# A change to a kernel

A Trainium2 kernel in Tile. Each change is traced through the code before it is run; then its result is given, and at the end why.

## The inputs

The reference program's inputs, by name, type and shape:

~~~text
x: float32 [2708, 512]
adj: float32 [2708, 2708]
L0_gnn_W: float32 [512, 512]
L0_gnn_b: float32 [512]
L2_gnn_W_sa: float32 [512, 512]
L2_gnn_a_sa: float32 [1, 1024]
L2_gnn_W_gcnb: float32 [512, 512]
L2_gnn_b_gcnb: float32 [512]
L2_gnn_Wa: float32 [1, 1024]
L2_gnn_ba: float32 [1]
L2_gnn_Wb: float32 [1, 1024]
L2_gnn_bb: float32 [1]
L3_gnn_weight: float32 [512, 512]
~~~

## The kernel

This version passes the check below. Parts that the changes do not touch are left out, as marked.

~~~python
from contextlib import ExitStack, contextmanager
import concourse.bass as bass
import concourse.tile as tile
from concourse import mybir
from concourse.masks import make_identity
from concourse._compat import with_exitstack
F32 = mybir.dt.float32
F32R = mybir.dt.float32r
BF16 = mybir.dt.bfloat16
F16 = mybir.dt.float16
I32 = mybir.dt.int32
AF = mybir.ActivationFunctionType
ALU = mybir.AluOpType
AX = mybir.AxisListType
PSUM = bass.MemoryType.PSUM
DRAM = bass.MemoryType.DRAM
P = 128
LN_EPS = 1e-5
HEAD_EPS = 1e-12
SUM_EPS = 1e-5
SLOPE = 0.01
MASKED = 1e30
# ... lines 23 to 26 left out
HALVES = ((0, 0), (3, 4), (3, 3), (2, 3), (2, 2), (2, 3), (2, 2), (2, 2), (2, 2), (2, 2), (2, 2),
          (2, 2), (2, 2), (1, 1), (1, 1), (1, 2), (1, 2), (1, 2), (1, 1), (1, 2), (1, 2), (0, 0))
HALF = 64
# ... lines 30 to 35 left out
def over_partitions(row: bass.AP, n: int):
    return bass.AP(tensor=row.tensor, offset=row.offset, ap=[[0, P], [1, n]])
# ... lines 38 to 56 left out
):
    nc = tc.nc
    N, D = x.shape
    KC = D // P
    NB = -(-N // P)
    W = 2 * P
    NG = -(-N // W)
    CH = 3
# ... lines 65 to 67 left out
    def rows(b: int) -> int:
        return min(P, N - b * P)
# ... lines 70 to 73 left out
    parts = [(j, min(CH, NFULL - j), P) for j in range(0, NFULL, CH)]
# ... lines 75 to 78 left out
    const = ctx.enter_context(tc.tile_pool(name="const", bufs=1))
    feat = ctx.enter_context(tc.tile_pool(name="feat", bufs=1))
    fa_ctx = ctx.enter_context(ExitStack())
    stream = ctx.enter_context(tc.tile_pool(name="stream", bufs=AHEAD + 1))
    work = ctx.enter_context(tc.tile_pool(name="work", bufs=2))
    small = ctx.enter_context(tc.tile_pool(name="small", bufs=4))
    ps_mm = ctx.enter_context(tc.tile_pool(name="ps_mm", bufs=6, space=PSUM))
# ... lines 86 to 90 left out
    ident = const.tile([P, P], F32, name="ident")
# ... lines 92 to 96 left out
    half = const.tile([P, NB], F32, name="half")
# ... lines 98 to 115 left out
    cols = const.tile([P, NB, 6], F32, name="cols")
# ... lines 117 to 136 left out
        ready = {}
        acc = {}
# ... lines 139 to 147 left out
                    b: [ps_mm.tile([P, D], F32, tag="mm", name=f"l{layer}_{n}_{b}") for n in products]
# ... lines 149 to 169 left out
        ps = ps_sm.tile([P, KC, P], dt, tag="sm", name=f"{name}p{b}")
# ... lines 171 to 177 left out
        ps = ps_mm.tile([P, D], F32, tag="mm", name=f"{name}{b}")
# ... lines 179 to 185 left out
            ps = ps_sm.tile([P, KC * P], F32, tag="sm", name=f"{name}{b0_}")
# ... lines 187 to 195 left out
        st = small.tile([P, 6], F32, tag="st", name=f"st_{name}")
        nc.vector.bn_stats(st[:m], t[:m])
        mv = small.tile([P, 2], F32, tag="mv", name=f"mv_{name}")
# ... lines 199 to 207 left out
    with tc.tile_pool(name="pre0", bufs=1) as pre:
# ... lines 209 to 227 left out
        nc.gpsimd.tensor_tensor(head, row_cnt, half, op=ALU.pow)
# ... lines 229 to 242 left out
    with tc.tile_pool(name="l1", bufs=1) as l1:
# ... lines 244 to 248 left out
            inc = l1.tile([P, CH, W], F32, tag="inc", name=f"inc{g}_{part}", bufs=PREP + 2)
# ... lines 250 to 264 left out
    with tc.tile_pool(name="l2", bufs=1) as l2:
        sl_row = l2.tile([P, N], F32, name="sl_row")
        with tc.tile_pool(name="pre2", bufs=1) as pre:
            wsa = pre.tile([P, KC, D], F32, name="wsa")
            weights(wsa, w_sa)
            wg = pre.tile([P, KC, D], F32, name="wg")
# ... lines 271 to 273 left out
            vrows = pre.tile([4 * KC, P], F32, name="vrows")
            nc.scalar.dma_start(vrows[: 2 * KC], wa.rearrange("o (c q) -> (o c) q", q=P))
            nc.scalar.dma_start(vrows[2 * KC :], wb.rearrange("o (c q) -> (o c) q", q=P))
            vec = pre.tile([P, 6, KC], F32, name="vec")
            pv = ps_sm.tile([P, KC * P], F32, tag="sm", name="pv")
# ... lines 279 to 292 left out
                pc = ps_sm.tile([P, KC * P], F32, tag="sm", name=f"pc{b}")
# ... lines 294 to 303 left out
        with tc.tile_pool(name="main2", bufs=2) as main:
# ... lines 305 to 342 left out
            def finish2(b, p_b, p_a):
                m = rows(b)
                g, ib = divmod(b, 2)
                pc = ps_sm.tile([P, KC * P], F32, tag="sm", name=f"ps2_{b}")
                for n, s in enumerate(sums[g]):
                    nc.tensor.matmul(
                        pc[:m, n : n + 1], s[:, ib * P : ib * P + m], ones, start=True, stop=True
                    )
                att = small.tile([P, 4], F32, tag="att", name=f"att{b}")
                nc.vector.tensor_scalar(att[:m, 2:3], pc[:m, 0:1], SUM_EPS, None, op0=ALU.add)
                nc.vector.reciprocal(att[:m, 2:3], att[:m, 2:3])
                nc.vector.tensor_tensor(
                    att[:m, 0:2], pc[:m, 1:3], cols[:m, b, 1:4:2], op=ALU.add
                )
                nc.scalar.activation(att[:m, 0:2], att[:m, 0:2], AF.Sigmoid)
                nc.vector.tensor_tensor(att[:m, 3:4], att[:m, 0:1], att[:m, 2:3], op=ALU.mult)
                t = work.tile([P, D], F32, tag="t", name=f"t2_{b}")
                nc.vector.tensor_scalar(t[:m], bg_row[:m], att[:m, 1:2], None, op0=ALU.mult)
                nc.vector.scalar_tensor_tensor(
                    t[:m], p_b[:m], att[:m, 1:2], t[:m], op0=ALU.mult, op1=ALU.add
                )
                nc.vector.scalar_tensor_tensor(
                    t[:m], p_a[:m], att[:m, 3:4], t[:m], op0=ALU.mult, op1=ALU.add
                )
                nc.scalar.activation(t[:m], t[:m], AF.Sigmoid)
                nc.vector.tensor_tensor(t[:m], t[:m], fb[b][:m], op=ALU.add)
                layernorm(fb[b], t, m, f"2_{b}")
            run_layer(2, ["b", "a"], prep2, finish2)
    fa_ctx.close()
    l3 = ctx.enter_context(tc.tile_pool(name="l3", bufs=1))
    xw = [l3.tile([P, D], F32R, tag=f"xw{b}", name=f"xw{b}") for b in range(NB)]
    with tc.tile_pool(name="pre3", bufs=1) as pre:
# ... lines 375 to 393 left out
        av = a[:r, :nj, :w]
        hi = l3.tile([P, CH, W], F32R, tag="hi", name=f"hi{g}_{part}", bufs=PREP + 2)
        lo = l3.tile([P, CH, W], F32R, tag="lo", name=f"lo{g}_{part}", bufs=PREP + 2)
# ... lines 397 to 412 left out
def sparse_layers(ctx, tc, x, adj, adj_t, w0_t, b0, w_sa, a_sa, w_gcnb, b_gcnb, wa, ba, wb, bb, w3_t,
                  out, over):
    nc = tc.nc
    N, D = x.shape
# ... lines 417 to 423 stand in the diff
        return tuple(range(NB)) if b == 0 else DIRECT.get(b, ())
    def tiles(b: int) -> int:
        return len(direct(b)) + ROOM[b]
    const = ctx.enter_context(tc.tile_pool(name="s_const", bufs=1))
# ... lines 428 to 435 stand in the diff
    ]
    index_of = {
        g[0]: const.tile([P, sum(ROOM[b] for b in g)], I32, tag=f"i{g[0]}", name=f"i{g[0]}")
        for g in GROUPS
    }
    at_of = {b: sum(ROOM[c] for c in g if c < b) for g in GROUPS for b in g}
    index = {
        b: index_of[g[0]][:, at_of[b] : at_of[b] + ROOM[b]] for g in GROUPS for b in g
# ... lines 444 to 450 stand in the diff
    ones = const.tile([P, 1], F32, name="s_ones")
    nc.vector.memset(ones, 1.0)
    sides = const.tile([P, 3], BF16, name="s_sides")
    nc.vector.memset(sides, 1.0)
    nc.vector.memset(sides[HALF:, 0:1], 0.0)
# ... lines 456 to 465 left out
    dia = const.tile([P, NB], F32, name="s_dia")
    dia_own = const.tile([P, NB], F32, name="s_dia_own")
    nc.vector.memset(dia_own, 0.0)
    dia_pos = const.tile([P, NB], F32, name="s_dia_pos")
# ... lines 470 to 484 stand in the diff
    @contextmanager
    def in_order():
        traced = nc.cur_bb.bb.instructions
        last = traced[-1]
# ... lines 489 to 503 left out
        r0, r1 = r[:m, 0, :n], r[:m, 1, :n]
# ... lines 505 to 507 left out
        for step_ in newton_steps(dst, v, r0, r1, n):
# ... lines 509 to 523 left out
        st = small.tile([P, 6], F32, tag="st", name=f"st_{name}")
        nc.vector.bn_stats(st[:m], t[:m])
        mv = small.tile([P, 2], F32, tag="mv", name=f"mv_{name}")
# ... lines 527 to 544 left out
    ps_mm = l01_ps.enter_context(tc.tile_pool(name="s_ps_mm", bufs=2, reuse_waits="tile", space=PSUM))
    l0_ps = ctx.enter_context(ExitStack())
    ps_t = l0_ps.enter_context(
        tc.tile_pool(name="s_ps_t", bufs=1, side="right", reuse_waits="tile", space=PSUM)
    )
    ps_s = l0_ps.enter_context(
        tc.tile_pool(name="s_ps_s", bufs=1, side="right", reuse_waits="tile", space=PSUM)
    )
    with tc.tile_pool(name="s_pre", bufs=1) as pre:
        TM = max(ROOM)
        TS = max(sum(ROOM[b] for b in g) for g in GROUPS)
# ... lines 556 to 582 left out
        zero = pre.tile([P, D], F32, tag="y", name="s_zero", bufs=3)[:, :P]
        nc.vector.memset(zero, 0.0)
        for d in (y_rows, x1_rows, x2_rows, xw_rows):
            z = zero.bitcast(F16)[:, :P] if d is xw_rows else zero
            nc.scalar.dma_start(
# ... lines 588 to 596 stand in the diff
            out=tri, in_=tri, pattern=[[1, P]], compare_op=ALU.is_gt, fill=0.0, base=0,
            channel_multiplier=-1,
# ... lines 599 to 613 left out
        nc.vector.tensor_scalar(off_dia, ident, 0.0, None, op0=ALU.is_equal)
# ... lines 615 to 618 left out
        order = pre.tile([P, TM], F32, name="s_order")
# ... lines 620 to 659 left out
        for mask in masks:
# ... lines 661 to 756 left out
            nc.vector.tensor_copy(base[:, 0, :n], search[g]["before"])
# ... lines 758 to 778 left out
            after = pre.tile([P, TA * P], BF16, tag="after", name=f"after{b0_}", bufs=1)
# ... lines 780 to 854 left out
        sum0 = ps_mm.tile([P, D], F32, tag="sum0", name="l0_0", bufs=1)
# ... lines 856 to 867 left out
            xt = pre.tile([P, KC, P], F32, tag="xt", name=f"xt0_{b}", bufs=2)
# ... lines 869 to 873 left out
            ps = ps_mm.tile([P, D], F32, tag="mm", name=f"y{b}")
# ... lines 875 to 1059 left out
        n_over = pre.tile([1, 1], F32, name="s_n_over")
        nc.vector.tensor_reduce(n_over, most, axis=AX.X, op=ALU.add)
        nc.vector.tensor_copy(over, n_over)
# ... lines 1063 to 1074 stand in the diff
        return f[j] if j else old0
    def span(b: int, i: int):
        t, (nu, nl) = i - len(direct(b)), HALVES[b]
        if 0 <= t < nu:
            return 0, HALF
        return (HALF if t >= ROOM[b] - nl else 0), rows(b)
    def runs_of(b: int, most: int):
        runs = []
        for i in range(tiles(b)):
            if runs and runs[-1][2] == span(b, i) and runs[-1][1] < most:
                i0, n, at = runs.pop()
                runs.append((i0, n + 1, at))
            else:
                runs.append((i, 1, span(b, i)))
        return runs
    def in_turns(b: int):
        kinds = {}
        for i in range(tiles(b)):
            kinds.setdefault(span(b, i), []).append(i)
        whole = kinds.pop((0, rows(b)))
        upper, lower = kinds.get((0, HALF), []), kinds.get((HALF, rows(b)), [])
        turns = []
        for k in range(max(len(upper), len(lower))):
            turns += upper[k : k + 1] + lower[k : k + 1]
        return whole + turns
    def add_tile(ps, b: int, i: int, weights, moving, order):
        r0, r1 = span(b, i)
# ... lines 1102 to 1106 left out
    sum1 = ps_mm.tile([P, D], F32, tag="sum1", name="l1_0", bufs=1)
    with tc.tile_pool(name="s_l0", bufs=10, reuse_waits="tile") as lp:
        a_row = lp.tile([P, 2, D], F32, tag="a_row", name="s_a_row", bufs=1)
        vec = lp.tile([P, 2, KC], F32, tag="vec", name="s_vec", bufs=1)
# ... lines 1111 to 1117 stand in the diff
                )
        def attention_columns(s: int):
# ... lines 1120 to 1136 stand in the diff
            neg = lp.tile([P, D], F32, tag="scr", name=f"s_neg{k}", bufs=1)
            nc.vector.tensor_scalar(neg, w3, 0.0, None, op0=ALU.is_lt)
# ... lines 1139 to 1143 left out
        def grow1(j: int):
            r = rows(j)
            inc = lp.tile([P, P], F32, tag="inc0", name=f"inc0_{j}", bufs=2)
# ... lines 1147 to 1150 left out
            nc.vector.tensor_tensor(inc[:r], inc[:r], a, op=ALU.add)
            nc.tensor.matmul(
                sum1, inc[:r], (f[j] if j else first[1])[:r, :D], start=(not grown1),
                stop=(len(grown1) == NB - 1),
            )
# ... lines 1156 to 1162 stand in the diff
        def several(*actions):
            def act():
# ... lines 1165 to 1177 left out
        for at, b in enumerate(sequence):
# ... lines 1179 to 1189 left out
                        src[i] = lp.tile([P, D], F32, tag="own", name=f"y_own{b}", bufs=1)
# ... lines 1191 to 1193 left out
                ps = ps_mm.tile([P, D], F32, tag="mm", name=f"l0_{b}")
# ... lines 1195 to 1206 left out
            nc.sync.dma_start(x1_rows[b * P : b * P + m, :], old[:m, :D])
            for step_ in between.get(at, []):
                step_()
        for b in sequence[-2:]:
# ... lines 1211 to 1269 stand in the diff
        t = work.tile([P, D], F32, tag="t", name=f"t1_{b}")
        nc.scalar.activation(t[:m], old[:m, :D], AF.Copy, scale=own1[:m, b : b + 1])
        nc.vector.scalar_tensor_tensor(
# ... lines 1273 to 1306 stand in the diff
                nd = len(direct(b))
                order_ = in_turns(b)
                src = {i: features(b, i, first[1]) for i in range(nd)}
                for i in order_:
                    if i >= nd:
# ... lines 1312 to 1322 stand in the diff
                    row = head_row[:, None, b * P + r0 : b * P + r1].to_broadcast(
                        [P, n, r1 - r0]
                    )
                    nc.vector.scalar_tensor_tensor(iv, a, 0.0, row, op0=ALU.is_gt, op1=ALU.mult)
                    nc.vector.tensor_tensor(iv, iv, a, op=ALU.add)
                    for i in range(n):
                        inc_of[i0 + i] = iv[:, i, :]
                for i in order_:
# ... lines 1331 to 1344 stand in the diff
    with tc.tile_pool(name="s_l2o", bufs=1, reuse_waits="tile") as op, \
            tc.tile_pool(name="s_l2", bufs=2, reuse_waits="tile") as lp, \
            tc.tile_pool(name="s_ps_pr", bufs=2, reuse_waits="tile", space=PSUM) as ps_pr, \
# ... lines 1348 to 1470 stand in the diff
            nc.vector.tensor_scalar(att[:m, 1:2], att[:m, 1:2], 1.0, None, op0=ALU.add)
            nc.vector.scalar_tensor_tensor(
                att[:m, 3:4], att[:m, 0:1], 1.0, att[:m, 2:3], op0=ALU.add, op1=ALU.mult
            )
            t = work.tile([P, D], F32, tag="t", name=f"t2_{b}")
            nc.vector.tensor_scalar(t[:m], bg_row[:m], att[:m, 1:2], None, op0=ALU.mult)
            for th, ps in ((t[:m, :H], pg[:m, :H]), (t[:m, H:], pc[:m, 1 : H + 1])):
                nc.vector.scalar_tensor_tensor(
# ... lines 1479 to 1485 stand in the diff
                t[:m], t[:m], 0.5, old[:m, :D], op0=ALU.mult, op1=ALU.add
            )
            layernorm(new[:m, :D], t, m, f"2_{b}", on_pool=True)
            bx = op.tile([P, D], BF16, tag="bx", name=f"bx{b}", bufs=2)
            nc.vector.tensor_scalar(bx[:m], new[:m, :D], 0.0, None, op0=ALU.is_gt)
            st["bx"] = bx
        def sign_product(b: int):
            m = rows(b)
            bx = state.pop(b)["bx"]
            tb = ps_s2.tile([P, KC, P], BF16, tag="sm", name=f"tb{b}")
            for k in range(KC):
# ... lines 1497 to 1503 stand in the diff
                )
            if b == 0:
                nc.scalar.copy(xw0, px)
            xw = op.tile([P, D], F16, tag="xw", name=f"xw{b}", bufs=2)
            nc.scalar.copy(xw[:m], px[:m])
            nc.scalar.dma_start(xw_rows[b * P : b * P + m, :], xw[:m])
        AHEAD2 = 2
# ... lines 1511 to 1542 stand in the diff
            tc.tile_pool(name="s_ps_w", bufs=1, reuse_waits="tile", space=PSUM) as ps_w, \
            tc.tile_pool(name="s_ps_3", bufs=3, reuse_waits="tile", space=PSUM) as ps_3:
# ... lines 1545 to 1548 left out
            p = lp.tile([P, 2, PW], F32R, tag="parts", name=f"p{name}", bufs=4)
# ... lines 1550 to 1569 left out
            st = small.tile([P, 6], F32, tag="st", name=f"st_3_{b}")
# ... lines 1571 to 1597 left out
        whole = [ps_w.tile([P, D], F32, tag=f"w{b}", name=f"l3_{b}") for b in range(WHOLE3)]
# ... lines 1599 to 1620 left out
        for at, b in enumerate(order3):
# ... lines 1622 to 1628 left out
            ps = ps_3.tile([P, D], F32, tag="mm", name=f"l3_{b}")
# ... lines 1630 to 1695 left out
):
# ... lines 1697 to 1717 left out
    for name, a in given.items():
        a = np.ascontiguousarray(a)
        arrays[f"in_{name}_dram"] = a
        args.append(
            nc.dram_tensor(
# ... lines 1723 to 1725 left out
    args.append(nc.dram_tensor("out_dram", x.shape, F32, kind="ExternalOutput").ap())
# ... lines 1727 to 1730 left out
~~~

## The check

Each version is built for the chip and then run in the instruction-level simulator with its race detector on. The run must end, and the outputs must be finite and agree with the reference within bounds. A version can fail by a data race, a semaphore race, a deadlock, NaN or inf, wrong values, a read of memory that it has not written, or a refusal by the build. The simulator fills memory that was never written with NaN and refuses most reads of bytes that still belong to an earlier tile. Tile gives a tile its slot at its first write; tiles of one tag take their slots in the order in which the code first writes them, while other ready work may be reordered; a deadlock over slots is found when the kernel is built.

## Change 1, to the kernel above

~~~diff
--- before.py
+++ after.py
@@ -417,7 +417,8 @@
     KC = D // P
     NB = -(-N // P)
     PAD = N
-    FW = D + 4
+    XW = 2 * D + 2
+    EXTRA = 4
     def rows(b: int) -> int:
         return min(P, N - b * P)
     def direct(b: int):
@@ -428,8 +429,8 @@
     feat = ctx.enter_context(tc.tile_pool(name="s_feat", bufs=1))
     small = ctx.enter_context(tc.tile_pool(name="s_small", bufs=4))
     dram = ctx.enter_context(tc.tile_pool(name="s_dram", bufs=1, space=DRAM))
-    f = [feat.tile([P, FW], F32, tag=f"f{b}", name=f"f{b}") for b in range(NB)]
-    f0_other = feat.tile([P, FW], F32, tag="f0_other", name="f0_other")
+    f = [feat.tile([P, D], F32, tag=f"f{b}", name=f"f{b}") for b in range(NB)]
+    f0_other = feat.tile([P, D], F32, tag="f0_other", name="f0_other")
     first = [f[0], f0_other]
     packed = [feat.tile([P, NB, P], F32, tag="a0", name="a0")] + [
         feat.tile([P, tiles(b), rows(b)], F32, tag=f"a{b}", name=f"a{b}") for b in range(1, NB)
@@ -444,7 +445,7 @@
     }
     y_rows = dram.tile([PAD + P, D], F32, tag="y_rows", name="y_rows")
     x1_rows = dram.tile([PAD + P, D], F32, tag="x1_rows", name="x1_rows")
-    x2_rows = dram.tile([PAD + P, FW], F32, tag="x2_rows", name="x2_rows")
+    x2_rows = dram.tile([PAD + P, XW], F32, tag="x2_rows", name="x2_rows")
     xw_rows = dram.tile([PAD + P, D], F16, tag="xw_rows", name="xw_rows")
     ident = const.tile([P, P], F32, name="s_ident")
     make_identity(nc, ident)
@@ -470,15 +471,13 @@
     own0 = const.tile([P, NB], F32, name="s_own0")
     own1 = const.tile([P, NB], F32, name="s_own1")
     head0_row = const.tile([P, P], F32, name="s_head0_row")
-    vl_row = const.tile([P, D], F32, name="s_vl_row")
-    for t in (*f, f0_other):
-        nc.vector.memset(t[:, D + 1 :], 0.0)
+    cols = const.tile([P, NB, EXTRA], F32, name="s_cols")
     def own_by_itself(b: int) -> bool:
         return b not in direct(b)
     def gathered(pool, dst_w: int, src, b: int, i: int, dtype=F32):
-        t = pool.tile([P, FW if dst_w > D else D], dtype, tag="xg", name=f"xg{b}_{i}")
+        t = pool.tile([P, dst_w], dtype, tag="xg", name=f"xg{b}_{i}")
         nc.gpsimd.indirect_dma_start(
-            out=t[:, :dst_w], out_offset=None, in_=src[:, :],
+            out=t, out_offset=None, in_=src[:, :],
             in_offset=bass.IndirectOffsetOnAxis(ap=index[b][:, i : i + 1], axis=0),
         )
         return t
@@ -588,9 +587,13 @@
                 d[PAD:, :D].rearrange("p (k i) -> p k i", i=P),
                 z[:, None, :].to_broadcast([P, KC, P]),
             )
-        masked = pre.tile([P, FW - D], F32, name="s_masked")
+        nc.scalar.dma_start(
+            x2_rows[PAD:, D : 2 * D].rearrange("p (k i) -> p k i", i=P),
+            zero[:, None, :].to_broadcast([P, KC, P]),
+        )
+        masked = pre.tile([P, XW - 2 * D], F32, name="s_masked")
         nc.vector.memset(masked, MASKED)
-        nc.scalar.dma_start(x2_rows[PAD:, D:], masked)
+        nc.scalar.dma_start(x2_rows[PAD:, 2 * D :], masked)
         tri = pre.tile([P, P], F32, name="s_tri")
         nc.vector.memset(tri, 1.0)
         nc.gpsimd.affine_select(
@@ -1063,12 +1066,11 @@
     l01 = ctx.enter_context(ExitStack())
     heads = l01.enter_context(tc.tile_pool(name="s_heads", bufs=1, reuse_waits="tile"))
     head_row = heads.tile([P, N], F32, name="s_head_row")
+    wsa = heads.tile([P, KC, D + EXTRA], F32, name="s_wsa")
     work = ctx.enter_context(tc.tile_pool(name="s_work", bufs=2, side="right", reuse_waits="tile"))
     w2 = ctx.enter_context(ExitStack())
     wp = w2.enter_context(tc.tile_pool(name="s_w2", bufs=1, side="right", reuse_waits="tile"))
-    wsa = wp.tile([P, KC, D], F32, name="s_wsa")
     bw = wp.tile([P, KC, D], BF16, name="s_bw")
-    vr_row = wp.tile([P, D], F32, name="s_vr_row")
     sequence = [0, 1, NB - 1, *range(2, NB - 1)]
     def features(b: int, i: int, old0):
         j = direct(b)[i]
@@ -1111,7 +1113,7 @@
         b0_row = lp.tile([P, D], F32, tag="b0_row", name="s_b0_row", bufs=1)
         nc.scalar.dma_start(b0_row, over_partitions(b0, D))
         def attention_loads():
-            nc.scalar.dma_start(wsa, w_sa.rearrange("(k p) o -> p k o", p=P))
+            nc.scalar.dma_start(wsa[:, :, :D], w_sa.rearrange("(k p) o -> p k o", p=P))
             for s in range(2):
                 nc.scalar.dma_start(
                     a_row[:, s, :], over_partitions(a_sa[0, s * D : (s + 1) * D], D)
@@ -1120,17 +1122,12 @@
             for k in range(KC):
                 scr = lp.tile([P, D], F32, tag="scr", name=f"scr{s}_{k}", bufs=1)
                 nc.vector.scalar_tensor_tensor(
-                    scr, wsa[:, k, :], 1.0, a_row[:, s, :], op0=ALU.mult, op1=ALU.mult,
+                    scr, wsa[:, k, :D], 1.0, a_row[:, s, :], op0=ALU.mult, op1=ALU.mult,
                     accum_out=vec[:, s, k : k + 1],
                 )
-        def attention_rows():
-            for s, row in enumerate((vl_row, vr_row)):
-                pv = ps_t.tile([P, KC, P], F32, tag="t", name=f"pv{s}")
-                for k in range(KC):
-                    nc.tensor.transpose(
-                        pv[:, k, :], vec[:, s, k : k + 1].to_broadcast([P, P]), ident
-                    )
-                nc.scalar.copy(row.rearrange("p (k i) -> p k i", i=P), pv)
+        def attention_sides():
+            for c, side in enumerate((1, 0)):
+                nc.vector.tensor_copy(wsa[:, :, D + c], vec[:, side, :])
         def signs(k: int):
             w3 = work.tile([P, D], F32, tag="xb", name=f"s_w3_{k}")
             nc.scalar.dma_start(w3, w3_t[k * P : (k + 1) * P, :])
@@ -1156,7 +1153,7 @@
             grown1.append(j)
         between = {
             2: [attention_loads], 4: [lambda: attention_columns(0)],
-            5: [lambda: attention_columns(1)], 6: [attention_rows],
+            5: [lambda: attention_columns(1)], 6: [attention_sides],
             8: [lambda: signs(0)], 10: [lambda: signs(1)], 12: [lambda: signs(2)],
             14: [lambda: signs(3)],
         }
@@ -1211,59 +1208,53 @@
             grow1(b)
     l0_ps.close()
     wp2 = w2.enter_context(tc.tile_pool(name="s_w22", bufs=1, side="right", reuse_waits="tile"))
-    vrows = wp2.tile([2 * KC, P], F32, name="s_vrows")
-    nc.scalar.dma_start(vrows[:KC], wa[0, :D].rearrange("(c q) -> c q", q=P))
-    nc.scalar.dma_start(vrows[KC:], wb[0, :D].rearrange("(c q) -> c q", q=P))
+    vrows = wp2.tile([2 * KC, 2, P], F32, name="s_vrows")
+    for c, lo in enumerate((D, 0)):
+        nc.scalar.dma_start(
+            vrows[:KC, c, :], wa[0, lo : lo + D].rearrange("(c q) -> c q", q=P)
+        )
+        nc.scalar.dma_start(
+            vrows[KC:, c, :], wb[0, lo : lo + D].rearrange("(c q) -> c q", q=P)
+        )
     bab = wp2.tile([P, 2], F32, name="s_bab")
     nc.scalar.dma_start(bab[:, 0:1], over_partitions(ba, 1))
     nc.scalar.dma_start(bab[:, 1:2], over_partitions(bb, 1))
-    own_row = wp2.tile([P, 2, D], F32, name="s_own_row")
-    nc.scalar.dma_start(own_row[:, 0, :], over_partitions(wa[0, D:], D))
-    nc.scalar.dma_start(own_row[:, 1, :], over_partitions(wb[0, D:], D))
     bg_row = wp2.tile([P, D], F32, name="s_bg_row")
     nc.scalar.dma_start(bg_row, over_partitions(b_gcnb, D))
-    wg = wp2.tile([P, KC, D + 2], F32, name="s_wg")
-    nc.scalar.dma_start(wg[:, :, :D], w_gcnb.rearrange("(k p) o -> p k o", p=P))
+    kept = [wp2.tile([P, D + EXTRA], F32, name=f"s_h{b}") for b in range(2)]
     l2_ps = ctx.enter_context(ExitStack())
     ps_acc = l2_ps.enter_context(
-        tc.tile_pool(name="s_ps_acc", bufs=2, side="right", reuse_waits="tile", space=PSUM)
+        tc.tile_pool(name="s_ps_acc", bufs=1, side="right", reuse_waits="tile", space=PSUM)
     )
     state = {}
     def old_new(b: int):
         return (f[b], f[b]) if b else (first[0], first[1])
     def open_block(b: int, pool, ps_pool, tag: str):
         m = rows(b)
-        old, _ = old_new(b)
         own = small.tile([P, 5], F32, tag="own", name=f"own{b}")
-        for c, row in enumerate((vl_row, own_row[:, 0, :], own_row[:, 1, :])):
-            scr = work.tile([P, D], F32, tag="xb", name=f"scr2_{b}_{c}")
-            nc.vector.scalar_tensor_tensor(
-                scr[:m], old[:m, :D], 1.0, row[:m], op0=ALU.mult, op1=ALU.mult,
-                accum_out=own[:m, c : c + 1],
-            )
-        nc.vector.tensor_tensor(own[:m, 1:3], own[:m, 1:3], bab[:m], op=ALU.add)
+        nc.vector.tensor_tensor(own[:m, 1:3], cols[:m, b, 2:4], bab[:m], op=ALU.add)
         slp = ps_pool.tile([P, KC * P], F32, tag=tag, name=f"slp{b}")
-        nc.tensor.transpose(slp[:, :m], own[:m, 0:1].to_broadcast([m, P]), ident[:m, :m])
+        nc.tensor.transpose(slp[:, :m], cols[:m, b, 1:2].to_broadcast([m, P]), ident[:m, :m])
         sl = pool.tile([P, P], F32, tag="sl", name=f"sl{b}")
         nc.vector.tensor_copy(sl[:, :m], slp[:, :m])
         esum = pool.tile([P, P], F32, tag="esum", name=f"esum{b}")
         state[b] = {"own": own, "sl": sl, "esum": esum, "src": {}, "ae": {}, "parts": []}
-    def weights_of(ev, av, sl, a, scores, name: str):
-        n = len(scores)
-        for i, score in enumerate(scores):
-            nc.scalar.activation(ev[:, i, :], sl, AF.Identity, bias=score)
-        nc.vector.scalar_tensor_tensor(ev, ev, SLOPE, ev, op0=ALU.mult, op1=ALU.max)
-        nc.vector.tensor_scalar(av, a, 0.0, MASKED, op0=ALU.is_equal, op1=ALU.mult)
-        nc.vector.tensor_tensor(ev, ev, av, op=ALU.add)
-        nc.scalar.activation(ev, ev, AF.Exp, scale=-1.0)
-    def add_products(b: int, src, ae, r: int, is_first: bool, is_last: bool, at):
-        acc = state[b]["acc"]
-        for k in range(KC):
-            nc.tensor.matmul(
-                acc[:, k, :].rearrange("p (h i) -> p h i", h=2)[:, :, at[0] : at[1]],
-                src[:r, k * P : (k + 1) * P], ae[:r],
-                start=(is_first and k % 2 == 0), stop=(is_last and k % 2 == 1),
-            )
+    banks = [0]
+    def open_sums(b: int):
+        k = banks[0] % 2
+        banks[0] += 1
+        state[b]["sums"] = [
+            ps_acc.tile([P, D], F32, tag=f"{c}{k}", name=f"{c}{b}") for c in ("e", "a")
+        ]
+    def weights_of(e, mask, parts):
+        for ev, _, sl, _, scores in parts:
+            for i, score in enumerate(scores):
+                nc.scalar.activation(ev[:, i, :], sl, AF.Identity, bias=score)
+        nc.vector.scalar_tensor_tensor(e, e, SLOPE, e, op0=ALU.mult, op1=ALU.max)
+        for _, mv, _, a, _ in parts:
+            nc.vector.tensor_scalar(mv, a, 0.0, MASKED, op0=ALU.is_equal, op1=ALU.mult)
+        nc.vector.tensor_tensor(e, e, mask, op=ALU.add)
+        nc.scalar.activation(e, e, AF.Exp, scale=-1.0)
     def finish1(b: int, ps):
         m = rows(b)
         old, new = (f[b], f[b]) if b else (first[1], first[0])
@@ -1273,34 +1264,66 @@
             t[:m], ps[:m], rdeg[:m, b : b + 1], t[:m], op0=ALU.mult, op1=ALU.add
         )
         layernorm(new[:m, :D], t, m, f"1_{b}", on_act=True)
-        nc.vector.scalar_tensor_tensor(
-            t[:m], new[:m, :D], 1.0, vr_row[:m], op0=ALU.mult, op1=ALU.mult,
-            accum_out=new[:m, D : D + 1],
-        )
-        nc.sync.dma_start(x2_rows[b * P : b * P + m, :], new[:m, :])
+        nc.sync.dma_start(x2_rows[b * P : b * P + m, :D], new[:m])
     with tc.tile_pool(name="s_l1", bufs=8, reuse_waits="tile") as lp:
-        pv = ps_mm.tile([P, D], F32, tag="mm", name="pv2")
-        nc.tensor.transpose(pv[:, : 2 * KC], vrows, ident[: 2 * KC, : 2 * KC])
-        nc.vector.tensor_copy(
-            wg[:, :, D:].rearrange("p k t -> p t k"),
-            pv[:, : 2 * KC].rearrange("p (t k) -> p t k", t=2),
-        )
-        def grow2(j: int, n: int):
-            r = rows(j)
-            st = state[0]
-            ae = lp.tile([P, 2, P], F32, tag="ae0", name=f"ae0_{j}", bufs=2)
-            av, ev = ae[:r, 0, :], ae[:r, 1, :]
-            a = packed[0][:r, j, :]
+        def gate_columns(dst, c: int, pool, tag: str):
+            pv = pool.tile([P, D], F32, tag=tag, name=f"pv2_{c}")
+            nc.tensor.transpose(pv[:, : 2 * KC], vrows[:, c, :], ident[: 2 * KC, : 2 * KC])
+            nc.vector.tensor_copy(
+                dst.rearrange("p k t -> p t k"),
+                pv[:, : 2 * KC].rearrange("p (t k) -> p t k", t=2),
+            )
+        gate_columns(wsa[:, :, D + 2 :], 0, ps_mm, "mm")
+        H = D // 2
+        hs = {}
+        def project1(j: int):
+            m = rows(j)
+            pt = ps_mm.tile([P, KC, P], F32, tag="sum0", name=f"xt1p_{j}", bufs=1)
+            for k in range(KC):
+                nc.tensor.transpose(pt[:, k, :m], f[j][:m, k * P : (k + 1) * P], ident[:m, :m])
+            xt = lp.tile([P, KC, P], F32, tag="xt1", name=f"xt1_{j}", bufs=2)
+            nc.scalar.copy(xt[:, :, :m], pt[:, :, :m])
+            p0 = ps_acc.tile([P, D], F32, tag="a1", name=f"h0_{j}")
+            p1 = ps_acc.tile([P, D], F32, tag="e1", name=f"h1_{j}")
+            for ps, w in ((p0[:m, :H], wsa[:, :, :H]), (p1[:m, : H + EXTRA], wsa[:, :, H:])):
+                for k in range(KC):
+                    nc.tensor.matmul(
+                        ps, xt[:, k, :m], w[:, k, :], start=(k == 0), stop=(k == KC - 1)
+                    )
+            h = kept[j] if j < 2 else lp.tile(
+                [P, D + EXTRA], F32, tag="h", name=f"h_{j}", bufs=4
+            )
+            nc.scalar.copy(h[:m, :H], p0[:m, :H])
+            nc.vector.tensor_copy(h[:m, H:], p1[:m, : H + EXTRA])
+            nc.sync.dma_start(x2_rows[j * P : j * P + m, D:], h[:m, : D + 2])
+            nc.vector.tensor_copy(cols[:m, j, :], h[:m, D:])
+            hs[j] = h
+        grown2 = []
+        def grow2(js):
+            r, n, st = rows(js[0]), len(js), state[0]
+            e = lp.tile([P, G2, P], F32, tag="e0", name=f"e0_{js[0]}", bufs=2)[:r, :n, :]
+            mask = lp.tile([P, G2, P], F32, tag="mask0", name=f"m0_{js[0]}", bufs=1)[:r, :n, :]
+            a = packed[0][:r, js[0] : js[0] + n, :]
             weights_of(
-                ev[:, None, :], av[:, None, :], st["sl"][:r], a[:, None, :],
-                [f[j][:r, D : D + 1]], f"0_{j}",
-            )
-            nc.scalar.copy(av, a)
-            if n:
-                nc.vector.tensor_tensor(st["esum"][:r], st["esum"][:r], ev, op=ALU.add)
-            else:
-                nc.vector.tensor_copy(st["esum"], ev)
-            add_products(0, f[j], ae, r, n == 0, n == NB - 1, (0, P))
+                e, mask, [(e, mask, st["sl"][:r], a, [cols[:r, j, 0:1] for j in js])]
+            )
+            for i in range(n):
+                if grown2 or i:
+                    nc.vector.tensor_tensor(
+                        st["esum"][:r], st["esum"][:r], e[:, i, :], op=ALU.add
+                    )
+                else:
+                    nc.vector.tensor_copy(st["esum"], e[:, i, :])
+            for i, j in enumerate(js):
+                at = dict(start=(not grown2), stop=(len(grown2) == NB - 1))
+                se, sa = st["sums"]
+                nc.tensor.matmul(se, e[:, i, :], hs.pop(j)[:r, :D], **at)
+                nc.tensor.matmul(sa, a[:, i, :], f[j][:r], **at)
+                grown2.append(j)
+        G2 = 2
+        left = [(0, 1), (NB - 1,)] + [
+            tuple(range(j, min(j + G2, NB - 1))) for j in range(2, NB - 1, G2)
+        ]
         for at, b in enumerate(sequence):
             m = rows(b)
             if b:
@@ -1312,11 +1335,11 @@
                         src[i] = gathered(lp, D, x1_rows, b, i - nd)
                 ps = ps_mm.tile([P, D], F32, tag="mm", name=f"l1_{b}")
                 inc_of = {}
-                for i0, n, (r0, r1) in runs_of(b, 4):
+                for i0, n, (r0, r1) in runs_of(b, 3):
                     a = packed[b][:, i0 : i0 + n, r0:r1]
                     half = r1 - r0 == HALF
                     inc = lp.tile(
-                        [P, 4, HALF if half else P], F32, tag=f"inc{int(half)}",
+                        [P, 3, HALF if half else P], F32, tag=f"inc{int(half)}",
                         name=f"inc{b}_{i0}", bufs=4 if half else 3,
                     )
                     iv = inc[:, :n, : r1 - r0]
@@ -1331,14 +1354,17 @@
                     add_tile(ps, b, i, inc_of[i], src[i][:, :D], order_)
             else:
                 ps = sum1
-            if at > 2:
-                grow2(sequence[at - 3], at - 3)
+            if left and left[0][-1] in sequence[: max(at - 2, 0)]:
+                grow2(left.pop(0))
             finish1(b, ps)
+            if at:
+                project1(sequence[at - 1])
             if at == 1:
                 open_block(0, wp2, ps_mm, "mm")
-                state[0]["acc"] = ps_acc.tile([P, KC, 2 * P], F32, tag="acc", name="acc0")
-        for n in range(NB - 3, NB):
-            grow2(sequence[n], n)
+                open_sums(0)
+        project1(sequence[-1])
+        for js in left:
+            grow2(js)
     l01.close()
     l01_ps.close()
     xw0 = feat.tile([P, D], F32R, tag="xw0", name="xw0")
@@ -1348,123 +1374,181 @@
             tc.tile_pool(name="s_ps_s2", bufs=2, reuse_waits="tile", space=PSUM) as ps_s2:
         ident_b = op.tile([P, P], BF16, name="s_ident_b")
         nc.vector.tensor_copy(ident_b, ident)
+        wg = op.tile([P, KC, D + 2], F32, name="s_wg")
+        nc.scalar.dma_start(wg[:, :, :D], w_gcnb.rearrange("(k p) o -> p k o", p=P))
+        gate_columns(wg[:, :, D:], 1, ps_s2, "sm")
         CH = 3
+        PAIRS = 2
         def parts_of_sums(b: int):
-            return ([None] if own_by_itself(b) else []) + runs_of(b, CH)
+            runs = runs_of(b, CH)
+            whole = [[r] for r in runs if r[2] == (0, rows(b))]
+            nd, (nu, nl) = len(direct(b)), HALVES[b]
+            halves = []
+            for k in range(0, max(nu, nl), PAIRS):
+                halves.append([
+                    (i0 + k, min(PAIRS, n - k), at)
+                    for i0, n, at in (
+                        (nd, nu, (0, HALF)), (tiles(b) - nl, nl, (HALF, rows(b)))
+                    )
+                    if n > k
+                ])
+            return whole + halves
+        def prepare_own(b: int):
+            m, own = rows(b), state[b]["own"]
+            if not own_by_itself(b):
+                return
+            nc.vector.tensor_tensor(
+                own[:m, 3:4], cols[:m, b, 1:2], cols[:m, b, 0:1], op=ALU.add
+            )
+            nc.vector.scalar_tensor_tensor(
+                own[:m, 3:4], own[:m, 3:4], SLOPE, own[:m, 3:4], op0=ALU.mult, op1=ALU.max
+            )
+            nc.scalar.activation(own[:m, 3:4], own[:m, 3:4], AF.Exp, scale=-1.0)
+            nc.vector.scalar_tensor_tensor(
+                own[:m, 4:5], dia_own[:m, b : b + 1], 0.0, own[:m, 3:4],
+                op0=ALU.not_equal, op1=ALU.mult,
+            )
+            h = lp.tile([P, D], F32, tag="h_own", name=f"h_own{b}", bufs=1)
+            nc.sync.dma_start(h[:m], x2_rows[b * P : b * P + m, D : 2 * D])
+            state[b]["h"] = h
         def prepare(b: int, c: int):
-            m = rows(b)
             st = state[b]
-            sl, esum = st["sl"], st["esum"]
-            run = st["parts"][c]
-            if run is None:
-                own = st["own"]
-                ae = lp.tile([P, 2, P], F32, tag="aeo", name=f"aeo{b}", bufs=2)
-                nc.vector.tensor_tensor(
-                    own[:m, 3:4], own[:m, 0:1], f[b][:m, D : D + 1], op=ALU.add
-                )
-                nc.vector.scalar_tensor_tensor(
-                    own[:m, 3:4], own[:m, 3:4], SLOPE, own[:m, 3:4], op0=ALU.mult, op1=ALU.max
-                )
-                nc.scalar.activation(own[:m, 3:4], own[:m, 3:4], AF.Exp, scale=-1.0)
-                nc.vector.scalar_tensor_tensor(
-                    own[:m, 4:5], dia_own[:m, b : b + 1], 0.0, own[:m, 3:4],
-                    op0=ALU.not_equal, op1=ALU.mult,
-                )
-                nc.scalar.activation(
-                    ae[:m, 0, :m], ident[:m, :m], AF.Copy, scale=dia_own[:m, b : b + 1]
-                )
-                if m < P:
-                    nc.vector.memset(esum, 0.0)
-                nc.scalar.activation(esum[:m, :m], ident[:m, :m], AF.Copy, scale=own[:m, 4:5])
-                nc.scalar.copy(ae[:m, 1, :m], esum[:m, :m])
-                st["ae"][c] = ae
-                return
-            i0, n, (r0, r1) = run
+            sl, esum, part = st["sl"], st["esum"], st["parts"][c]
             nd = len(direct(b))
-            for i in range(i0, i0 + n):
-                if i < nd:
-                    st["src"][i] = features(b, i, first[0])
+            width = sum(n * (r1 - r0) for _, n, (r0, r1) in part)
+            e_all = lp.tile([P, CH * P], F32, tag="ae", name=f"ae{b}_{c}", bufs=3)[:, :width]
+            mask = lp.tile([P, CH * P], F32, tag="mask", name=f"mask{b}_{c}", bufs=1)[:, :width]
+            views, at = [], 0
+            for i0, n, (r0, r1) in part:
+                scores = []
+                for i in range(i0, i0 + n):
+                    if i < nd:
+                        j = direct(b)[i]
+                        st["src"][i] = (f[j], kept[j])
+                        scores.append(cols[:, j, 0:1])
+                    else:
+                        g = gathered_2(b, i - nd)
+                        st["src"][i] = (g[:, :D], g[:, D : 2 * D])
+                        scores.append(g[:, 2 * D : 2 * D + 1])
+                w = r1 - r0
+                views.append((
+                    e_all[:, at : at + n * w].rearrange("p (t i) -> p t i", t=n),
+                    mask[:, at : at + n * w].rearrange("p (t i) -> p t i", t=n),
+                    sl[:, r0:r1], packed[b][:, i0 : i0 + n, r0:r1], scores,
+                ))
+                at += n * w
+            weights_of(e_all, mask, views)
+            for (i0, n, (r0, r1)), (ev, *_) in zip(part, views):
+                for i in range(n):
+                    st["ae"][i0 + i] = ev[:, i, :]
+                if c == 0:
+                    nc.vector.tensor_reduce(
+                        esum[:, r0:r1, None], ev.rearrange("p t i -> p i t"), axis=AX.X,
+                        op=ALU.add,
+                    )
+                elif n == 1:
+                    nc.vector.tensor_tensor(
+                        esum[:, r0:r1], esum[:, r0:r1], ev[:, 0, :], op=ALU.add
+                    )
                 else:
-                    st["src"][i] = gathered_2(b, i - nd)
-            a = packed[b][:, i0 : i0 + n, r0:r1]
-            ae = lp.tile([P, CH * 2 * P], F32, tag="ae", name=f"ae{b}_{i0}", bufs=3)
-            ae = ae[:, : n * 2 * (r1 - r0)].rearrange("p (t h i) -> p t h i", t=n, h=2)
-            av, ev = ae[:, :, 0, :], ae[:, :, 1, :]
-            weights_of(
-                ev, av, sl[:, r0:r1], a, [st["src"][i][:, D : D + 1] for i in range(i0, i0 + n)],
-                f"{b}_{i0}",
-            )
-            nc.vector.tensor_copy(av, a)
-            if c == 0:
-                nc.vector.tensor_reduce(
-                    esum[:, :m, None], ev.rearrange("p t i -> p i t"), axis=AX.X, op=ALU.add
-                )
-            elif n == 1:
-                nc.vector.tensor_tensor(
-                    esum[:, r0:r1], esum[:, r0:r1], ev[:, 0, :], op=ALU.add
-                )
-            else:
-                part = lp.tile([P, P], F32, tag="part", name=f"part{b}_{i0}")
-                nc.vector.tensor_reduce(
-                    part[:, r0:r1, None], ev.rearrange("p t i -> p i t"), axis=AX.X, op=ALU.add
-                )
-                nc.vector.tensor_tensor(
-                    esum[:, r0:r1], esum[:, r0:r1], part[:, r0:r1], op=ALU.add
-                )
-            st["ae"][c] = ae
+                    some = lp.tile([P, P], F32, tag="part", name=f"part{b}_{i0}")
+                    nc.vector.tensor_reduce(
+                        some[:, r0:r1, None], ev.rearrange("p t i -> p i t"), axis=AX.X,
+                        op=ALU.add,
+                    )
+                    nc.vector.tensor_tensor(
+                        esum[:, r0:r1], esum[:, r0:r1], some[:, r0:r1], op=ALU.add
+                    )
         def gathered_2(b: int, t: int):
-            g = lp.tile([P, FW], F32, tag="xg", name=f"xg2_{b}_{t}", bufs=7)
+            g = lp.tile([P, XW], F32, tag="xg", name=f"xg2_{b}_{t}", bufs=7)
             nc.gpsimd.indirect_dma_start(
                 out=g, out_offset=None, in_=x2_rows[:, :],
                 in_offset=bass.IndirectOffsetOnAxis(ap=index[b][:, t : t + 1], axis=0),
             )
             return g
         def accumulate(b: int, c: int):
-            m = rows(b)
             st = state[b]
             if c == 0:
-                st["acc"] = ps_acc.tile([P, KC, 2 * P], F32, tag="acc", name=f"acc{b}")
-            ae, run = st["ae"].pop(c), st["parts"][c]
-            last = c == len(st["parts"]) - 1
-            if run is None:
-                add_products(b, f[b], ae[:, :, :m], m, True, last, (0, m))
-                return
-            i0, n, at = run
-            for i in range(n):
-                add_products(
-                    b, st["src"][i0 + i], ae[:, i], P, c == 0 and i == 0, last and i == n - 1, at
-                )
-        H = D // 2
+                open_sums(b)
+            order = in_turns(b)
+            part = st["parts"][c]
+            mine = {i for i0, n, _ in part for i in range(i0, i0 + n)}
+            todo = [i for i in order if i in mine]
+            def products(i: int, which: str):
+                xv, hv = st["src"][i]
+                r0, r1 = span(b, i)
+                ps, weights, moving = (
+                    (st["sums"][0], st["ae"][i], hv[:, :D]) if which == "e"
+                    else (st["sums"][1], packed[b][:, i, r0:r1], xv)
+                )
+                nc.tensor.matmul(
+                    ps[r0:r1], weights, moving, start=(i == order[0]),
+                    stop=all(span(b, k) != (r0, r1) for k in order[order.index(i) + 1 :])
+                    and (r1 - r0 == HALF or all(span(b, k) == (r0, r1) for k in order)),
+                )
+            while todo:
+                i = todo.pop(0)
+                products(i, "e")
+                if todo and span(b, i)[1] == HALF and span(b, todo[0])[0] == HALF:
+                    k = todo.pop(0)
+                    products(k, "a")
+                    products(i, "a")
+                    products(k, "e")
+                else:
+                    products(i, "a")
+        def take_sums(b: int):
+            m, st = rows(b), state[b]
+            x_ = old_new(b)[0]
+            t = lp.tile([P, D], F32, tag="sum_a", name=f"sum_a{b}", bufs=1)
+            if own_by_itself(b):
+                nc.vector.scalar_tensor_tensor(
+                    t[:m], x_[:m], dia_own[:m, b : b + 1], st["sums"][1][:m],
+                    op0=ALU.mult, op1=ALU.add,
+                )
+            else:
+                nc.scalar.copy(t[:m], st["sums"][1][:m])
+            st["a"] = t
+        def transpose2(b: int):
+            m, st = rows(b), state[b]
+            tp = ps_s2.tile([P, KC, P], F32, tag="sm", name=f"tp{b}")
+            for k in range(KC):
+                nc.tensor.transpose(
+                    tp[:, k, :m], st["a"][:m, k * P : (k + 1) * P], ident[:m, :m]
+                )
+            pt = op.tile([P, KC, P], F32, tag="pt", name=f"pt2_{b}", bufs=1)
+            nc.scalar.copy(pt[:, :, :m], tp[:, :, :m])
+            st["pt"] = pt
         def project2(b: int):
             m = rows(b)
             st = state[b]
-            acc = st["acc"]
-            pt = op.tile([P, KC, 2, P], F32, tag="pt", name=f"pt2_{b}", bufs=1)
-            for k in range(0, KC, 2):
-                nc.scalar.copy(
-                    pt[:, k : k + 2, :, :m],
-                    acc[:, k : k + 2, :].rearrange("p k (h i) -> p k h i", h=2)[:, :, :, :m],
-                )
-            pc = ps_s2.tile([P, KC * P], F32, tag="sm", name=f"pc{b}")
+            pt = st["pt"]
+            pc = ps_pr.tile([P, D], F32, tag="pr", name=f"pc{b}")
+            pg = ps_pr.tile([P, D], F32, tag="pr", name=f"pg{b}")
             nc.tensor.matmul(pc[:m, 0:1], st["esum"][:, :m], ones, start=True, stop=True)
-            ph = ps_pr.tile([P, D], F32, tag="pr", name=f"ph{b}")
-            pg = ps_pr.tile([P, D], F32, tag="pr", name=f"pg{b}")
-            for h, ps, w in (
-                (0, pg[:m, :H], wg[:, :, :H]), (0, pc[:m, 1 : H + 3], wg[:, :, H:]),
-                (1, ph[:m], wsa),
-            ):
+            for ps, w in ((pg[:m, :H], wg[:, :, :H]), (pc[:m, 1 : H + 3], wg[:, :, H:])):
                 for k in range(KC):
                     nc.tensor.matmul(
-                        ps, pt[:, k, h, :m], w[:, k, :], start=(k == 0), stop=(k == KC - 1)
-                    )
-            st.update(pc=pc, ph=ph, pg=pg)
+                        ps, pt[:, k, :m], w[:, k, :], start=(k == 0), stop=(k == KC - 1)
+                    )
+            st.update(pc=pc, pg=pg)
         def finish2(b: int):
             m = rows(b)
             st = state[b]
-            own, pc, ph, pg = st["own"], st["pc"], st["ph"], st["pg"]
+            own, pc, pg = st["own"], st["pc"], st["pg"]
             old, new = old_new(b)
             att = small.tile([P, 4], F32, tag="att", name=f"att{b}")
-            nc.vector.tensor_scalar(att[:m, 2:3], pc[:m, 0:1], SUM_EPS, None, op0=ALU.add)
+            part = st["sums"][0]
+            if own_by_itself(b):
+                u = work.tile([P, D], F32, tag="xb", name=f"u{b}")
+                nc.vector.scalar_tensor_tensor(
+                    u[:m], st["h"][:m], own[:m, 4:5], part[:m], op0=ALU.mult, op1=ALU.add
+                )
+                part = u
+                nc.vector.scalar_tensor_tensor(
+                    att[:m, 2:3], pc[:m, 0:1], SUM_EPS, own[:m, 4:5], op0=ALU.add, op1=ALU.add
+                )
+            else:
+                nc.vector.tensor_scalar(att[:m, 2:3], pc[:m, 0:1], SUM_EPS, None, op0=ALU.add)
             nc.vector.reciprocal(att[:m, 2:3], att[:m, 2:3])
             nc.vector.tensor_tensor(att[:m, 0:2], pc[:m, H + 1 : H + 3], own[:m, 1:3], op=ALU.add)
             nc.scalar.activation(att[:m, 0:2], att[:m, 0:2], AF.Tanh, scale=0.5)
@@ -1479,7 +1563,7 @@
                     th, ps, att[:m, 1:2], th, op0=ALU.mult, op1=ALU.add
                 )
             nc.vector.scalar_tensor_tensor(
-                t[:m], ph[:m], att[:m, 3:4], t[:m], op0=ALU.mult, op1=ALU.add
+                t[:m], part[:m], att[:m, 3:4], t[:m], op0=ALU.mult, op1=ALU.add
             )
             nc.scalar.activation(t[:m], t[:m], AF.Tanh, scale=0.25)
             nc.vector.scalar_tensor_tensor(
@@ -1497,7 +1581,7 @@
                 nc.tensor.transpose(tb[:, k, :m], bx[:m, k * P : (k + 1) * P], ident_b[:m, :m])
             xt = op.tile([P, KC, P], BF16, tag="xt3", name=f"xt3_{b}", bufs=2)
             nc.scalar.copy(xt[:, :, :m], tb[:, :, :m])
-            px = ps_pr.tile([P, D], F32, tag="pr", name=f"px{b}")
+            px = ps_s2.tile([P, D], F32, tag="sm", name=f"px{b}")
             for k in range(KC):
                 nc.tensor.matmul(
                     px[:m], xt[:, k, :m], bw[:, k, :], start=(k == 0), stop=(k == KC - 1)
@@ -1511,32 +1595,40 @@
         def open_and_list(b: int):
             open_block(b, lp, ps_s2, "sm")
             state[b]["parts"] = parts_of_sums(b)
+            prepare_own(b)
         order2 = sequence[1:]
         open_and_list(order2[0])
-        ready = 0
+        take_sums(0)
+        ready, two_back, back = 0, None, 0
+        def finish_back(b: int):
+            project2(b)
+            finish2(b)
         for at, b in enumerate(order2):
             nxt = order2[at + 1] if at + 1 < len(order2) else None
             if nxt:
                 open_and_list(nxt)
+            behind = [lambda b=back: transpose2(b), lambda b=back: finish_back(b)]
+            if two_back is not None:
+                behind.append(lambda b=two_back: sign_product(b))
             for c in range(len(state[b]["parts"])):
                 if c >= ready:
                     prepare(b, c)
                 accumulate(b, c)
+                if behind:
+                    behind.pop(0)()
             ready = 0
             if nxt:
                 ready = min(AHEAD2, len(state[nxt]["parts"]))
                 for c in range(ready):
                     prepare(nxt, c)
-            if at == 0:
-                project2(0)
-                finish2(0)
-            else:
-                sign_product(order2[at - 1])
-            project2(b)
-            finish2(b)
-            if at == 0:
-                sign_product(0)
-        sign_product(order2[-1])
+            for step_ in behind:
+                step_()
+            take_sums(b)
+            two_back, back = back, b
+        transpose2(back)
+        finish_back(back)
+        sign_product(two_back)
+        sign_product(back)
     l2_ps.close()
     w2.close()
     with tc.tile_pool(name="s_l3", bufs=11, reuse_waits="tile") as lp, \
~~~

### Trace

1. Hunks in order.
 - Constants: `FW` becomes `XW = 2*D+2` and `EXTRA = 4`. `f` narrows to `[P, D]` and `x2_rows` widens to XW.
 - Const: `vl_row` and the memsets of f's tail go, and `cols` comes. `gathered` allocates `[P, dst_w]`.
 - Padding rows get zero in columns D:2D and MASKED in 2D:.
 - `wsa` moves to `heads` with four extra columns. `vr_row` goes. `attention_rows` becomes `attention_sides`.
 - `vrows` gains an axis, `own_row` goes, `wg` moves to `op`, and `kept` is new. `ps_acc` becomes bufs=1 with tags e0, a0, e1, a1.
 - `open_block`, `weights_of`, `finish1`, `project1`, `grow2` and the layer-1 loop are rewritten, and inc runs shrink from 4 to 3.
 - Layer 2: parts, own term, prepare, accumulate, take_sums, transpose2, project2 and finish2 are rewritten, and `px` moves to "sm".
 - The layer-2 loop is pipelined one block deeper.

2. PSUM count. HALVES has 22 entries, so NB = 22; `H + EXTRA`, the k-pairing and the one-bank tiles fit D = 512, KC = 4. Layer 1 holds mm×2, sum0, sum1 and four `ps_acc` tags: 8 banks. `l0_ps.close()` precedes `ps_acc`. Layer 2 holds four plus `ps_pr` 2 plus `ps_s2` 2, again 8, after `l01_ps.close()`. It fits exactly.

3. Who fills `wsa` before `project1`? Columns :D come from the DMA in `attention_loads`. D and D+1 come from `attention_sides`, at turn 6 after both `attention_columns`. D+2: comes from `gate_columns(wsa[:, :, D + 2 :], 0, ...)`, ahead of the loop. In `(1, 0)`, column D is the right side and D+1 the left. Gate column c=0 uses `lo = D`, the half that the removed `own_row` held, and c=1 uses lo=0 for `wg`, as the old `vrows` did. After the transpose, column t*KC+k matches `(t k)`. So cols = right, left, own gate a, own gate b, and the uses `cols[..., 0:1]`, `1:2` and `2:4` agree.

4. x2 rows. `finish1` writes `:D`; `project1` writes `D:` from `h[:m, : D + 2]`, and XW-D = D+2. A gather reads x at :D, h at D:2D and the score at 2D. The padding rows are filled for all three ranges: the loop gives :D, the new DMA D:2D, and `masked` is `[P, 2]`. No byte of a gathered row is unwritten. A padding score of 1e30 stays finite with another 1e30 added, and Exp of its negative gives 0.

5. Layer-1 schedule: is `hs[j]` always present? `grow2` needs its last j in `sequence[:at-2]`, while `sequence[:at-1]` has been projected by then.
 - at=1 projects 0 and opens block 0; at=2 projects 1; at=3 projects 21.
 - at=4 grows (0,1) and projects 2. at=5 grows (21,) and projects 3. at=6 grows nothing. at=7 grows (2,3).
 - at=21 grows (16,17) and projects 19. After the loop 20 is projected, then (18,19) and (20,) grow.
 - All 22 are grown, so `start` falls on the first and `stop` at length 21.

 Live "h" tiles peak at three (4,5,6, and 18,19,20) against bufs=4, with 0 and 1 in `kept`. Block 21 has its own group, so `r = rows(js[0])` is right for every group. `esum` is first copied with r = 128.

6. Do `p0`/`p1` in tags a1/e1 collide with the open sums? `banks[0]` starts at 0, so block 0 takes e0/a0. Layer 2's first block takes k=1 after the last `project1` copies. Next comes k=0, which needs block 0's readers finished: `take_sums(0)` and `finish_back(0)`, the latter emitted in iteration 0, before iteration 1's `open_sums`. In general, iteration at+1 reuses the banks of `back`, whose `finish_back` is emitted in iteration at, by `behind` or by the trailing `for step_ in behind`. No cycle.

7. Is a cycle possible over other slots?
 - `h_own` has bufs=1, yet iteration at issues nxt's load while b's h waits for `finish2(b)` in iteration at+1. The load must wait for that read. Does `finish2(b)` need the new load? No: only `finish2(nxt)` reads it, and no printed layer-2 sync transfer sits behind it that `finish2(b)` needs. The chain is linear.
 - esum, bufs=2: back, b and nxt overlap, and nxt's waits for `project2(back)`, which uses nothing of nxt even when emitted later.
 - own: three live of 4. bx: back and two_back, two of 2; `sign_product(two_back)` follows `finish_back(back)` and frees one before the next.
 - xg: two parts ahead hold at most 3 + 4 = 7 of 7, and each block's accumulates are all emitted before nxt is prepared. ae: two of 3.

8. Accumulation flags. `in_turns` puts whole tiles first and `parts_of_sums` puts whole runs first, so `order[0]` is in part 0 and its matmul starts the bank over all of `[0:rows(b)]`. The half tiles then add without a clear. The PSUM page of the Trainium skill says a start clears the bank only on the quadrants written; only one start is issued per bank, and e and a have separate banks. The half parts take `nd+k` and `tiles-nl+k`, up to 2 each: for (3,4), k=0 gives 2+2 and k=2 gives 1+2. The widest part is 4×64 = 256 of 384 columns. The swapped e/a order keeps each span's order, so the final `stop` of each half comes last.

9. Own term. Before, the diagonal went into esum and the products. Now `take_sums` adds dia_own·x to the a sum, `finish2` adds own[4]·h to the e sum, and the denominator adds own[4]. The algebra agrees: the sum of e·(x·Wsa) equals (the sum of e·x)·Wsa. `x_` is f[b] before `finish2(b)` overwrites it. `own[:, 0]` is never written, and no printed line reads it now.

10. Operand legality. Each new Vector instruction has one PSUM tensor (`st["sums"]`, or `pc` with `own` from SBUF). The weights and moving operands are SBUF fp32. Lower half outputs start at partition 64. The vector inputs start at partition 0, so there is no quadrant mismatch.

11. `kept[j]` exists only for j = 0, 1, while `DIRECT` is left out. A j above 1 in `DIRECT` would fail, but no printed line shows one.

12. Space, by differences per partition.
 - Layer 1 adds about 13 KiB (h 8, xt1 4, e0 and mask0 less ae0 1) and sheds about 14 (wg 8, own_row 4, vl and vr rows 4, inc 2.5, less kept 4).
 - Layer 2 adds about 28 (xg 14, wg 8, h_own, sum_a, mask) and sheds about 28 (wsa 8, ae 4.5, aeo 2, pt 2, rows and old wg).

 The absolute total cannot be formed from the printed lines; growth is near zero.

13. Weighing. No fault was found. The riskiest new access is `h_own` with one slot across the deeper pipeline; it is closed because only `finish2(nxt)` reads that load. The residual risk is space and the unseen `DIRECT`. The forecast is a pass.

Verdict before the run: it passes the check (chance of passing: 75 in 100).

### Result

The version passed the check. It also gave the right result on a Trainium2 chip.

## Why change 1 passed

A near version produced NaN or inf:

~~~text
NonfiniteError: x2_rows_126 has 128 nan elements, 0.09746588693957114% of the runs that the gather moves
~~~

From that version to this one:

~~~diff
--- before.py
+++ after.py
@@ -1296,5 +1296,5 @@
             nc.scalar.copy(h[:m, :H], p0[:m, :H])
             nc.vector.tensor_copy(h[:m, H:], p1[:m, : H + EXTRA])
-            nc.sync.dma_start(x2_rows[j * P : j * P + m, D : 2 * D + 1], h[:m, : D + 1])
+            nc.sync.dma_start(x2_rows[j * P : j * P + m, D:], h[:m, : D + 2])
             nc.vector.tensor_copy(cols[:m, j, :], h[:m, D:])
             hs[j] = h
~~~

`x2_rows` has rows of `XW = 2 * D + 2` elements, and `gathered_2` moves whole rows, since its destination is `[P, XW]` and its source `x2_rows[:, :]`. Every column of every row therefore has to be written, including one that no printed line reads: the scores come from `g[:, 2 * D : 2 * D + 1]`, so column 2D+1 is only carried along.

Two writers cover a real row. `finish1` stores `:D`, and `project1` stores `h[:m, : D + 2]` into `D:`, which is 2D+2-D = D+2 wide. `h` itself is filled by the copies into `:H` and `H:`. Padding rows get zeros in the first 2D columns and `masked` in the last two.

The near version stored only `D : 2 * D + 1`, one column short. Its message fits: 128 NaN elements in 0.0974659% of the runs is 128 of 131328, or 128 × 1026, which is one column of a 128-row gather with D = 512. The message does not name the column; 2D+1 follows from the differing line.

The check as stated gives one half of the rule: never-written memory holds NaN, and a read of memory that the version has not written is a failure. That the runs a gather moves are tested, and not only the outputs, is read from the message. The harm of that column on a chip was not run; the passing version was right on one.

The trace in hindsight. Step 4 decided it: "No byte of a gathered row is unwritten" is what the near run tests.

Step 8: "The widest part is 4×64 = 256 of 384 columns" is true of half parts only; a whole run of `CH = 3` tiles takes 3 × 128 = 384, an exact fit.

Step 10: "Each new Vector instruction has one PSUM tensor" is false; `nc.vector.tensor_copy(cols[:m, j, :], h[:m, D:])` has none.

Step 12: the layer-2 sheds, "about 28", list items that sum to 32.5 KiB; `kept`, 4 KiB, goes unnamed there.

Step 11 rested on the left-out `DIRECT`, and step 12 on a total that cannot be formed; the pass settles both for the build and the simulator. Step 13 ranked `h_own` above the row coverage that a near version actually broke.

To carry over. When a change widens a DRAM row that a gather moves whole, add up the column ranges of all its writers, for real and padding rows alike, against the row width, including columns that nothing reads afterwards.
